# A change to a kernel

A Trainium2 kernel in Tile for eight cores. Each change is traced through the code before it is run; then its result is given, and at the end why.

## The inputs

From the reference program:

~~~python
kernel_name = 'mk_hybrid_d1_jaxref_r4_96247f'
~~~

The reference program's inputs, by name, type and shape, before any split over the cores:

~~~text
L0_attn_a_x: bfloat16 [16, 512, 256]
L0_attn_a_ln_gamma: bfloat16 [256]
L0_attn_a_ln_beta: bfloat16 [256]
L0_attn_a_Wq: bfloat16 [256, 256]
L0_attn_a_bq: bfloat16 [256]
L0_attn_a_Wk: bfloat16 [256, 256]
L0_attn_a_bk: bfloat16 [256]
L0_attn_a_Wv: bfloat16 [256, 256]
L0_attn_a_bv: bfloat16 [256]
L0_attn_a_Wo: bfloat16 [256, 256]
L0_attn_a_bo: bfloat16 [256]
L0_attn_b_Wq: bfloat16 [256, 256]
L0_attn_b_bq: bfloat16 [256]
L0_attn_b_Wk: bfloat16 [256, 256]
L0_attn_b_bk: bfloat16 [256]
L0_attn_b_Wv: bfloat16 [256, 256]
L0_attn_b_bv: bfloat16 [256]
L0_attn_b_Wo: bfloat16 [256, 256]
L0_attn_b_bo: bfloat16 [256]
L0_attn_b_pos_bias: bfloat16 [16, 1023]
L0_ffn_w_gate: bfloat16 [704, 256]
L0_ffn_w_up: bfloat16 [704, 256]
L0_ffn_w_down: bfloat16 [256, 704]
~~~

## The kernel

This version passes the check below. Parts that the changes do not touch are left out, as marked.

~~~python
import numpy as np
import ml_dtypes
import concourse.bass as bass
import concourse.tile as tile
from concourse import mybir
F32 = mybir.dt.float32
BF = mybir.dt.bfloat16
FP16 = mybir.dt.float16
U16 = mybir.dt.uint16
AF = mybir.ActivationFunctionType
ALU = mybir.AluOpType
AX = mybir.AxisListType
PSUM = bass.MemoryType.PSUM
D = 256
L = 512
# ... lines 16 to 18 left out
EPS = 1e-5
NEG = -1.0e9
PFX_A = "L0_attn_a_"
PFX_B = "L0_attn_b_"
# ... lines 23 to 26 left out
def _bf(a):
    return np.asarray(a, np.float32).astype(ml_dtypes.bfloat16)
def _consts():
    c = {}
    c["ident"] = _bf(np.eye(128))
    j64 = np.zeros((128, 64))
    for p in range(128):
        j64[p, 63 - p % 64] = 1.0
    c["j64"] = _bf(j64)
    neg = np.zeros((128, 2, 128))
    i64 = np.zeros((128, 64))
    for p in range(128):
        i64[p, p % 64] = 1.0
        for cc in range(2):
            neg[p, cc, : 64 * cc + p % 64] = NEG
    c["negm"] = _bf(neg.reshape(128, 256))
    c["i64"] = _bf(i64)
    dsel = np.zeros((128, 2, 4, 32))
    sel = np.zeros((128, 4, 2, 128))
    for q in range(4):
        for r in range(4):
            for cc in range(2):
                dsel[32 * r + 16, cc, q, cc * 16 + 4 * q + r] = 1.0
                sel[cc * 16 + 4 * q + r, q, cc, 32 * r : 32 * r + 16] = 1.0
    c["dsel"] = _bf(dsel.reshape(128, 256))
    c["sel"] = _bf(sel.reshape(128, 8 * 128))
    blk = np.zeros((128, 128))
    for p in range(128):
# ... lines 55 to 61 stand in the diff
    rope = np.concatenate([np.cos(fr).T[m], np.sin(fr).T[m]], axis=1).astype(np.float32)
# ... lines 63 to 87 stand in the diff
    nc = k.nc
# ... lines 89 to 159 stand in the diff
    return out
def prep_b(k, ins):
    nc, cp, sp = k.nc, k.const, k.prep
    k.wB = {}
    for n in ("Wq", "Wk", "Wv", "Wo"):
        t = sp.tile([128, 2, D], BF, name="rawB_" + n, tag="raw", bufs=4)
        src = ins[PFX_B + n]
        if n == "Wo":
            for kk in range(2):
                nc.sync.dma_start(
                    out=t[:, kk, :],
                    in_=src[:, :].rearrange("(b t) f -> t b f", t=16)[8 * kk : 8 * kk + 8],
                )
            tp = sp.tile([128, 2, 512], BF, name="padB_" + n, tag="wopad")
            nc.gpsimd.memset(tp[:], 0.0)
            for o in range(2):
                nc.gpsimd.tensor_copy(
                    tp[:, o, :].rearrange("p (h e) -> p h e", e=32)[:, :, 0:16], t[:, o, :].rearrange("p (h e) -> p h e", e=16)
                )
            nk = 4
        else:
            nc.sync.dma_start(out=t[:], in_=src[:, :].rearrange("(k p) f -> p k f", p=128))
            tp = sp.tile([128, 2, D], BF, name="permB_" + n, tag="perm")
            for o in range(2):
                nc.gpsimd.tensor_copy(tp[:, o, :].rearrange("p (t b) -> p t b", t=16), t[:, o, :].rearrange("p (b t) -> p t b", t=16))
            nk = 2
        pad = n in ("Wq", "Wk")
        wt = cp.tile([128, nk, 512 if pad else D], BF, name="wB_" + n)
        if pad:
            nc.gpsimd.memset(wt[:], 0.0)
# ... lines 190 to 196 stand in the diff
                    wt[:, kk, :].rearrange("p (h e) -> p h e", e=32)[:, :, 0:16], ps[:, kk, :].rearrange("p (h e) -> p h e", e=16)
                )
# ... lines 199 to 207 stand in the diff
    for i, n in enumerate(("bq", "bk")):
        pv = prow[:, i * 512 : (i + 1) * 512].rearrange("a (h e) -> a h e", e=32)
        nc.vector.tensor_copy(pv[:, :, 0:16], rows[:, i * D : (i + 1) * D].rearrange("a (h e) -> a h e", e=16))
        if n == "bk":
            nc.vector.memset(pv[:, :, 16:17], 1.0)
    k.bvB = cp.tile([1, D], BF, name="bvB")
    nc.sync.dma_start(out=k.bvB[:], in_=ins[PFX_B + "bv"][:].rearrange("(a f) -> a f", a=1))
# ... lines 215 to 221 stand in the diff
        t = cp.tile([128, 960], BF, name=f"T{c}")
        for g in range(2):
            src = bass.AP(base.tensor, base.offset + (4 * (c // 2) + c % 2 + 2 * g) * 1023, [[1, 64], [1, 960]])
            nc.sync.dma_start(out=t[64 * g : 64 * g + 64, :], in_=src)
        k.T.append(t)
def quant_w(k, src, P, C, N, nm):
    nc, sp = k.nc, k.prep
    nb = N // 16
    v = nc.vector
    ab = sp.tile([P, C, N], BF, name="qab" + nm)
    v.tensor_scalar(ab[:].bitcast(U16), src[:].bitcast(U16), 0x7FFF, None, ALU.bitwise_and)
    sc = sp.tile([P, C, nb], F32, name="qsc" + nm)
    v.tensor_reduce(sc[:], ab[:].rearrange("p c (b t) -> p c b t", t=16), AX.X, ALU.max)
    v.tensor_scalar(sc[:], sc[:], 1.0 / 6.0, 1e-12, ALU.mult, ALU.max)
    rs = sp.tile([P, C, nb], F32, name="qrs" + nm)
    v.reciprocal(rs[:], sc[:])
    v.tensor_scalar(rs[:], rs[:], 2.0**-14, None, ALU.mult)
    v.tensor_scalar(sc[:], sc[:], 2.0**14, None, ALU.mult)
    xs = sp.tile([P, C, N], FP16, name="qxs" + nm)
    out = sp.tile([P, C, N], BF, name="qout" + nm)
    for c in range(C):
        v.tensor_tensor(
            xs[:, c, :].rearrange("p (b t) -> p b t", t=16),
            src[:, c, :].rearrange("p (b t) -> p b t", t=16),
            rs[:, c, :].unsqueeze(2).to_broadcast([P, nb, 16]),
            ALU.mult,
        )
    q = ab[:].bitcast(U16)
    v.tensor_scalar(q, xs[:].bitcast(U16), -0.25, 1.0 / 512.0, ALU.add, ALU.mult)
    v.tensor_scalar(xs[:].bitcast(U16), q, 512.0, None, ALU.mult)
    for c in range(C):
        v.tensor_tensor(
            out[:, c, :].rearrange("p (t b) -> p b t", t=16),
            xs[:, c, :].rearrange("p (b t) -> p b t", t=16),
            sc[:, c, :].unsqueeze(2).to_broadcast([P, nb, 16]),
            ALU.mult,
        )
    return out
def load_ffn(k, ins):
    nc, sp = k.nc, k.prep
    pid = nc.sync.partition_id()
    k.rawgu = sp.tile([88, 2, D], BF, name="raw_gu")
    for w, n in enumerate(("gate", "up")):
        src = ins["L0_ffn_w_" + n][:, :].rearrange("(b c tt) f -> c tt b f", c=8, tt=2)
        for tt in range(2):
            nc.sync.dma_start(out=k.rawgu[tt * 44 : (tt + 1) * 44, w, :], in_=src[bass.ds(pid, 1), tt])
    k.rawd = sp.tile([32, 1, FF], BF, name="raw_d")
    src = ins["L0_ffn_w_down"][:, :].rearrange("(b c tt) f -> c tt b f", c=8, tt=2)
    for tt in range(2):
        nc.sync.dma_start(out=k.rawd[tt * 16 : (tt + 1) * 16, 0, :], in_=src[bass.ds(pid, 1), tt])
def prep_ffn(k):
    nc, cp, sp = k.nc, k.const, k.prep
# ... lines 274 to 282 stand in the diff
            o = w * 176 + kk * 88
            nc.tensor.transpose(ps[:, o : o + 88], qgu[:, w, kk * 128 : (kk + 1) * 128], k.ident[0:88, 0:88])
    for c in range(6):
        n = 128 if c < 5 else 64
# ... lines 287 to 296 stand in the diff
        inc = cc.remote_dma_broadcast_einops(k.wall[:], mine[:], remote_sem=recv, repeat="R p f -> S p R f")
        cc.wait_inc(recv, inc, acquire=[k.wall[:]])
def w_gu(k, w, kk, n0):
    o = w * 176 + kk * 88
    return k.wall[:, n0 // 88 : n0 // 88 + 4, o : o + 88]
def w_down(k, c, n):
    return k.wall[0:n, :, 352 + 32 * c : 384 + 32 * c]
# ... lines 304 to 316 stand in the diff
def transpose_in(k, src, xt, n0, eng):
    nc = k.nc
    n = src.shape[1]
# ... lines 320 to 326 stand in the diff
    else:
        nc.vector.tensor_copy(dst, ps[:])
def proj(k, xt, w, ch, name):
    nc = k.nc
    ps = mm_tile(k, [128, L], F32, name)
    for kk in range(2):
        nc.tensor.matmul(ps[:], lhsT=w[:, kk, ch * 128 : (ch + 1) * 128], rhs=xt[:, kk, :], start=kk == 0, stop=kk == 1)
    return ps
def proj_v(k, xt, wv, bv, vp):
    nc = k.nc
    for j in range(0, 4, 2):
        ps = mm_tile(k, [128, 2, D], F32, "pv")
        for jj in range(2):
            for kk in range(2):
                nc.tensor.matmul(
                    ps[:, jj, :],
                    lhsT=xt[:, kk, (j + jj) * 128 : (j + jj + 1) * 128],
                    rhs=wv[:, kk, :],
                    start=kk == 0,
                    stop=False,
                )
            nc.tensor.matmul(ps[:, jj, :], lhsT=k.ones[0:1, 0:128], rhs=bv[:], start=False, stop=True)
        nc.vector.tensor_copy(
            vp[:, j : j + 2, :].rearrange("p j (h e) -> p j h e", e=32)[:, :, :, 0:16],
            ps[:].rearrange("p j (h e) -> p j h e", e=16),
        )
def qk_a(k, st):
    nc = k.nc
    xt = st.xt
    q = k.work.tile([128, 2, L], BF, name="qA", tag="q")
    kt = k.work.tile([128, 4, 2, L], BF, name="kA", tag="k")
    kv = [kt[:, p] for p in range(4)]
    for ch in range(2):
        for i, n in enumerate(("Wq", "Wk")):
            p0 = proj(k, xt, k.wA[n], ch, "p0")
            t1 = k.work.tile([128, L], F32, name="rt1", tag="rt1")
            nc.vector.scalar_tensor_tensor(t1[:], p0[:], k.bA[:, 4 * i + ch : 4 * i + ch + 1], k.cosT, ALU.add, ALU.mult)
            p1 = proj(k, xt, k.wA[n + "r"], ch, "p1")
            t2 = k.work.tile([128, L], F32, name="rt2", tag="rt2")
            nc.vector.scalar_tensor_tensor(t2[:], p1[:], k.bA[:, 4 * i + 2 + ch : 4 * i + 3 + ch], k.sinT, ALU.add, ALU.mult)
            if n == "Wq":
                nc.gpsimd.tensor_tensor(q[:, ch, :], t1[:], t2[:], ALU.add)
            else:
                kr = k.work.tile([128, L], BF, name="kr", tag="kr")
# ... lines 371 to 377 stand in the diff
    xt = st.xt
    q = k.work.tile([128, 4, L], BF, name="qB", tag="q")
    kt = k.work.tile([128, 2, 4, L], BF, name="kB", tag="k")
    for c in range(4):
        p0 = mm_tile(k, [128, L], F32, "p0")
        for kk in range(2):
            nc.tensor.matmul(
                p0[:], lhsT=k.wB["Wq"][:, kk, c * 128 : (c + 1) * 128], rhs=xt[:, kk, :], start=kk == 0, stop=False, skip_group_check=True
# ... lines 386 to 399 stand in the diff
    nc = k.nc
    q0 = ih * HL
    if kind == "A":
        kc, qc = st.kv[2 * quad + p][:, ch], st.q[:, ch]
    else:
        kc, qc = st.kv[p][:, 2 * ch + quad], st.q[:, 2 * ch + quad]
    for c in range(2):
        for x in range(2):
            rows = slice(64 * x, 64 * x + 64)
            nc.tensor.matmul(
                s[64 * c : 64 * c + 64, x, i0:HL],
                lhsT=kc[rows, jb * 128 + 64 * c : jb * 128 + 64 * c + 64],
                rhs=qc[rows, q0 + i0 : q0 + HL],
                start=True,
                stop=kind == "A" and jb // 2 != ih,
                tile_position=(64 * x, 64 * c),
            )
    if kind == "A" and jb // 2 != ih:
        return
    for c in range(2):
        for x in range(2):
            rows = slice(64 * x, 64 * x + 64)
            if kind == "A":
                lhsT, rhs, w = k.i64[rows, :], k.negm[rows, 128 * c : 128 * c + 128], 128
            else:
                x0 = 448 - 128 * jb - 64 * c + q0
                lhsT, rhs, w = k.j64[rows, :], k.T[2 * (2 * ch + quad) + p][rows, x0 : x0 + HL], HL
            nc.tensor.matmul(
                s[64 * c : 64 * c + 64, x, i0 : i0 + w], lhsT=lhsT, rhs=rhs, start=False, stop=True, tile_position=(64 * x, 64 * c)
            )
def attention(k, kind, st, vp, ih):
    nc = k.nc
    nj = 2 * ih + 2 if kind == "A" else 4
    ob = k.work.tile([128, 4, HL], BF, name="ob", tag="ob")
    def pv(o, pt, ch, jb, i0):
        for quad in range(2):
            for r in range(4):
                h = ch * 8 + (4 * (r // 2) + 2 * quad + r % 2 if kind == "A" else 4 * quad + r)
                nc.tensor.matmul(
                    o[32 * r : 32 * r + 32, quad, i0:HL],
                    lhsT=vp[:, jb, 32 * h : 32 * h + 32],
                    rhs=pt[:, 4 * quad + r, i0:HL],
# ... lines 442 to 444 left out
                    skip_group_check=True,
                )
        if jb == nj - 1:
            nc.scalar.copy(ob[:, 2 * ch : 2 * ch + 2, :], o[:])
            if ch == 1:
                st.done[ih] = ob
    for ch in range(2):
        o = k.po.tile([128, 2, HL], F32, name="o")
        for jb in range(nj):
            i0 = max(0, jb * 128 - ih * HL) if kind == "A" else 0
            pt = k.ppool.tile([128, 8, HL], BF, name="pt")
            for quad in range(2):
                for p in range(2):
# ... lines 458 to 464 stand in the diff
                    k.pvq.append(lambda o=o, pt=pt, c=ch, j=jb, z=i0: pv(o, pt, c, j, z))
                yield
# ... lines 467 to 474 stand in the diff
    for c in range(2):
        for q in range(4):
            nc.tensor.matmul(den[:], lhsT=k.dsel[:, c, q, :], rhs=ob[:, q, c * 128 : (c + 1) * 128], start=n == 0, stop=n == 7)
            n += 1
# ... lines 479 to 484 stand in the diff
        for q in range(2):
            for c in range(2):
                nc.tensor.matmul(
# ... lines 488 to 500 stand in the diff
            nc.tensor.matmul(ps[:, i, :], lhsT=on[:, q, i * 128 : (i + 1) * 128], rhs=wo[:, q, :], start=q == 0, stop=False)
        nc.tensor.matmul(ps[:, i, :], lhsT=k.ones[0:1, 0:128], rhs=bo[:], start=False, stop=True)
# ... lines 503 to 533 stand in the diff
    st.res = k.resid.tile([128, 4, D], F32, name="resA", tag="r")
    for i in range(4):
        g.tensor_scalar(
            st.res[:, i, :].rearrange("p (t b) -> p t b", t=16),
            xin[:, i, :].rearrange("p (b t) -> p t b", t=16),
            r1[:, i : i + 1],
            nm[:, i : i + 1],
            ALU.mult,
            ALU.add,
        )
# ... lines 544 to 563 stand in the diff
    qp = k.qpool
    ab = qp.tile([128, n, width], BF, name="ab" + nm)
    nc.vector.tensor_scalar(ab[:].bitcast(U16), src[:].bitcast(U16), 0x7FFF, None, ALU.bitwise_and)
    wdt = width
    while wdt > nb:
        hf = wdt // 2
        nc.vector.tensor_tensor(ab[:, :, 0:hf], ab[:, :, 0:hf], ab[:, :, hf:wdt], ALU.max)
        wdt = hf
    sc = qp.tile([128, n, nb], F32, name="sc" + nm)
    nc.vector.tensor_scalar(sc[:], ab[:, :, 0:nb], post / 6.0, 1e-12, ALU.mult, ALU.max)
    rs = qp.tile([128, n, nb], F32, name="rs" + nm)
    nc.vector.reciprocal(rs[:], sc[:])
    rsb = qp.tile([128, n, nb], BF, name="rsb" + nm)
    nc.vector.tensor_scalar(rsb[:], rs[:], post * 2.0**-14, None, ALU.mult)
    scb = qp.tile([128, n, nb], BF, name="scb" + nm)
    nc.vector.tensor_scalar(scb[:], sc[:], 2.0**14, None, ALU.mult)
    xs = src[:].bitcast(FP16)
    def v4(t):
        return t.rearrange("p n (t b) -> p n t b", t=16)
    def bc(t):
        return t[:].unsqueeze(2).to_broadcast([128, n, 16, nb])
# ... lines 585 to 607 stand in the diff
            if tail:
                g = k.ps.tile([128, 2, L], F32, name="s")[:, 0, 0:352]
            else:
                g = mm_tile(k, [128, 352], F32, "g")[:, :]
            u = mm_tile(k, [128, 352], F32, "u")[:, :]
            for w, ps in ((0, g), (1, u)):
                for kk in range(2):
                    nc.tensor.matmul(
                        ps, lhsT=xt[:, kk, ii * 128 : (ii + 1) * 128], rhs=w_gu(k, w, kk, n0), start=kk == 0, stop=kk == 1
                    )
            if tail:
                sg = k.work.tile([128, 352], BF, name="sgt", tag="sg")
                nc.scalar.activation(sg[:], g, AF.Silu)
            else:
                th = k.work.tile([128, 352], F32, name="th", tag="th")
                nc.scalar.activation(th[:], g, AF.Tanh, scale=0.5)
# ... lines 624 to 669 stand in the diff
    k.tc, k.nc = tc, nc
    x = ins["L0_attn_a_x"]
# ... lines 672 to 678 stand in the diff
        tc.tile_pool(name="qpool", bufs=2) as k.qpool,
        tc.tile_pool(name="ps", bufs=2, space=PSUM) as k.ps,
        tc.tile_pool(name="po", bufs=1, space=PSUM) as k.po,
# ... lines 682 to 704 stand in the diff
            return t
        def epi_a(b, ih):
            if ih == 0:
                stage(b, "x1")
            yield from epilogue(k, st[b], ih, k.woA, k.boA, st[b].res, st[b].x1)
        def epi_b(b, ih):
            if ih == 0:
                stage(b, "x3")
            yield from epilogue(k, st[b], ih, k.wB["Wo"], k.boB, st[b].x2, st[b].x3)
        def ffn1(b, ih):
            if ih == 0:
                stage(b, "x2")
# ... lines 717 to 723 stand in the diff
                    d[:].rearrange("p (t b) -> p t b", t=16),
# ... lines 725 to 745 stand in the diff
    spans = ((0, 6), (6, 8))
    every = [nc.dram_tensor(f"every{n}", [128, 8, (b - a) * D], BF) for n, (a, b) in enumerate(spans)]
    def send(cc, n, sem):
        a, b = spans[n]
        mine = obf[:, a:b, :].rearrange("p i f -> p (i f)")
        return cc.remote_dma_broadcast_einops(every[n][:, :, :], mine, remote_sem=sem, repeat="R p f -> S p R f")
    def store(n):
        a, b = spans[n]
        for r in range(8):
            eng = nc.sync if r % 2 == 0 else nc.scalar
            eng.dma_start(out=o[r, :, a:b, :], in_=every[n][:, r, :].rearrange("p (i f) -> p i f", f=D))
    with tc.collective(replica_groups=[list(range(8))], shared_outs=[e[:, :, :] for e in every], sems=2) as cc:
        s0, s1 = cc.sems
        inc0 = send(cc, 0, s0)
        last()
        cc.wait_inc(s0, inc0, acquire=[every[0][:, :, :]])
        store(0)
        inc1 = send(cc, 1, s1)
        cc.wait_inc(s1, inc1, acquire=[every[1][:, :, :]])
        store(1)
~~~

## The check

Each version is built for the chip and then run in the instruction-level simulator with its race detector on. The run must end, and the outputs must be finite and agree with the reference within bounds. A version can fail by a data race, a semaphore race, a deadlock, NaN or inf, wrong values, a read of memory that it has not written, or a refusal by the build. The simulator fills memory that was never written with NaN and refuses most reads of bytes that still belong to an earlier tile. Tile gives a tile its slot at its first write; tiles of one tag take their slots in the order in which the code first writes them, while other ready work may be reordered; a deadlock over slots is found when the kernel is built. The race detector takes semaphore waits and drains, with what follows from them, as order. Queue order serves between TensorE's matmuls and transposes, except in the row-tile case below; on another engine it does not order a compute instruction's write after an earlier compute instruction's read, whatever the distance. It also counts as data races, when nothing orders them, two engines on one PSUM bank and 32-partition quadrant, reads included; two matmuls from different row tiles of one tiling mode into one bank and quadrant; and two Pool instructions in which different Q7 cores both read or both write the same 16 partitions, the cores being counted from each operand's start partition. A wait on an engine's compute instruction covers its earlier compute instructions. Most reads of SBUF or PSUM bytes last written under another tensor's name are refused, padding included.

## Change 1, to the kernel above

~~~diff
--- before.py
+++ after.py
@@ -55,7 +55,7 @@
         if p % 32 < 16:
             blk[p, p // 32 * 32 + 16] = -STAND_BETA * 4.0
     c["blk"] = _bf(blk)
-    c["ones"] = _bf(np.ones((128, L)))
+    c["ones"] = _bf(np.ones((128, 128)))
     inv = 1.0 / 10000.0 ** (np.arange(0, 16, 2, dtype=np.float32) / 16)
     fr = np.arange(L, dtype=np.float32)[:, None] * inv[None, :].astype(np.float32)
     m = (np.arange(128) % 16) // 2
@@ -63,25 +63,38 @@
     p = np.arange(128)
     masks = [(p // 16) % 4 == e for e in range(4)] + [(p // 32) % 2 == e for e in range(2)]
     masks = np.stack(masks, axis=1).astype(np.float32)
-    c["f32c"] = np.concatenate([rope, masks, -0.5 * np.ones((128, 4), np.float32)], axis=1)
+    c["rope"] = rope
+    c["small"] = np.concatenate([masks, -0.5 * np.ones((128, 4), np.float32)], axis=1)
     return c
 class Ctx:
     pass
 def load_consts(k):
     nc, cp = k.nc, k.const
     cs = _consts()
-    for name, arr in cs.items():
-        d = nc.inline_tensor(arr, name="cst_" + name)
-        t = cp.tile(list(arr.shape), F32 if arr.dtype == np.float32 else BF, name="c_" + name)
-        nc.scalar.dma_start(out=t[:], in_=d[:, :])
-        setattr(k, name, t)
-    k.dsel = k.dsel[:].rearrange("p (c q m) -> p c q m", c=2, q=4)
-    k.sel = k.sel[:].rearrange("p (q c m) -> p q c m", q=4, c=2)
-    k.cosT = k.f32c[:, 0:L]
-    k.sinT = k.f32c[:, L : 2 * L]
-    k.mA = [k.f32c[:, 2 * L + e : 2 * L + e + 1] for e in range(4)]
-    k.mB = [k.f32c[:, 2 * L + 4 + e : 2 * L + 5 + e] for e in range(2)]
-    k.mhalf = k.f32c[:, 2 * L + 6 : 2 * L + 10]
+    first = ("ident", "ones")
+    later = ("i64", "negm", "j64", "dsel", "sel", "blk")
+    for group, names in (("c0", first), ("c1", later)):
+        arr = np.concatenate([cs[n] for n in names], axis=1)
+        d = nc.inline_tensor(arr, name="cst_" + group)
+        t = cp.tile(list(arr.shape), BF, name=group)
+        k.loads[group] = lambda t=t, d=d: nc.scalar.dma_start(out=t[:], in_=d[:, :])
+        o = 0
+        for n in names:
+            w = cs[n].shape[1]
+            setattr(k, n, t[:, o : o + w])
+            o += w
+    for n in ("rope", "small"):
+        d = nc.inline_tensor(cs[n], name="cst_" + n)
+        t = cp.tile(list(cs[n].shape), F32, name=n)
+        k.loads[n] = lambda t=t, d=d: nc.scalar.dma_start(out=t[:], in_=d[:, :])
+        setattr(k, n, t)
+    k.dsel = k.dsel.rearrange("p (c q m) -> p c q m", c=2, q=4)
+    k.sel = k.sel.rearrange("p (q c m) -> p q c m", q=4, c=2)
+    k.cosT = k.rope[:, 0:L]
+    k.sinT = k.rope[:, L : 2 * L]
+    k.mA = [k.small[:, e : e + 1] for e in range(4)]
+    k.mB = [k.small[:, 4 + e : 5 + e] for e in range(2)]
+    k.mhalf = k.small[:, 6:10]
 def mm_tile(k, shape, dt, name):
     return k.pmm.tile(shape, dt, name=name, tag="mm")
 def row_to_col(k, dst_ap, row_ap):
@@ -89,71 +102,66 @@
     n = row_ap.shape[1] // 128
     ps = mm_tile(k, [128, n], F32, "r2c")
     for i in range(n):
-        nc.tensor.matmul(ps[:, i : i + 1], lhsT=row_ap[:, i * 128 : (i + 1) * 128], rhs=k.one32[:], start=True, stop=True)
+        nc.tensor.matmul(
+            ps[:, i : i + 1], lhsT=row_ap[:, i * 128 : (i + 1) * 128], rhs=k.ones[0:1, 0:1], start=True, stop=True
+        )
     nc.vector.tensor_copy(dst_ap, ps[:, :])
 def prep_a(k, ins):
     nc, cp, sp = k.nc, k.const, k.prep
-    w = {}
-    for n in ("Wq", "Wk", "Wv"):
-        t = sp.tile([128, 2, D], BF, name="raw_" + n, tag="raw", bufs=4)
-        nc.sync.dma_start(out=t[:], in_=ins[PFX_A + n][:, :].rearrange("(k p) o -> p k o", p=128))
-        w[n] = t
-    gam = sp.tile([128, 2], BF, name="gam")
-    bet = sp.tile([128, 2], BF, name="bet")
-    rows = sp.tile([1, 4 * D], BF, name="rowsA", tag="rows")
-    nc.scalar.dma_start(out=gam[:], in_=ins[PFX_A + "ln_gamma"][:].rearrange("(k p) -> p k", p=128))
-    nc.scalar.dma_start(out=bet[:], in_=ins[PFX_A + "ln_beta"][:].rearrange("(k p) -> p k", p=128))
-    for i, n in enumerate(("bq", "bk", "bv", "bo")):
-        nc.scalar.dma_start(out=rows[:, i * D : (i + 1) * D], in_=ins[PFX_A + n][:].rearrange("(a f) -> a f", a=1))
-    gam32 = sp.tile([128, 2], F32, name="gam32")
-    nc.vector.tensor_copy(gam32[:], gam[:])
-    k.one32 = cp.tile([1, 1], F32, name="one32")
-    nc.vector.memset(k.one32[:], 1.0)
     k.wA = {}
     for n in ("Wq", "Wk", "Wv"):
-        t = cp.tile([128, 2, D], BF, name="wA_" + n)
-        for kk in range(2):
-            if n == "Wq":
-                nc.vector.tensor_scalar(t[:, kk, :], w[n][:, kk, :], gam32[:, kk : kk + 1], 0.25, ALU.mult, ALU.mult)
-            else:
-                nc.vector.tensor_scalar(t[:, kk, :], w[n][:, kk, :], gam32[:, kk : kk + 1], None, ALU.mult)
-        k.wA[n] = t
-        if n != "Wv":
-            r = cp.tile([128, 2, D], BF, name="wAr_" + n)
-            tv = t[:].rearrange("p k (m two) -> p k m two", two=2)
-            rv = r[:].rearrange("p k (m two) -> p k m two", two=2)
-            nc.scalar.mul(rv[:, :, :, 0], tv[:, :, :, 1], -1.0)
-            nc.scalar.copy(rv[:, :, :, 1], tv[:, :, :, 0])
-            k.wA[n + "r"] = r
-    brow = sp.tile([1, 4 * D], F32, name="browA", tag="brow")
+        k.wA[n] = cp.tile([128, 2, D], BF, name="wA_" + n)
+    k.brow = sp.tile([1, 8, 128], BF, name="browA", tag="browA")
     k.bvA = cp.tile([1, D], BF, name="bvA")
-    for i, n in enumerate(("Wq", "Wk", "Wv")):
-        ps = mm_tile(k, [1, D], F32, "brow")
-        for kk in range(2):
-            nc.tensor.matmul(ps[:], lhsT=bet[:, kk : kk + 1], rhs=w[n][:, kk, :], start=kk == 0, stop=kk == 1)
-        if n == "Wv":
-            nc.vector.tensor_tensor(k.bvA[:], ps[:], rows[:, 2 * D : 3 * D], ALU.add)
-        else:
-            dst = brow[:, 2 * i * D : (2 * i + 1) * D]
-            rot = brow[:, (2 * i + 1) * D : (2 * i + 2) * D].rearrange("a (m two) -> a m two", two=2)
-            nc.vector.tensor_tensor(dst, ps[:], rows[:, i * D : (i + 1) * D], ALU.add)
-            if n == "Wq":
-                nc.vector.tensor_scalar(dst, dst, 0.25, None, ALU.mult)
-            dv = dst.rearrange("a (m two) -> a m two", two=2)
-            nc.vector.tensor_scalar(rot[:, :, 0], dv[:, :, 1], -1.0, None, ALU.mult)
-            nc.vector.tensor_copy(rot[:, :, 1], dv[:, :, 0])
-    k.bA = cp.tile([128, 8], F32, name="bA")
-    row_to_col(k, k.bA[:], brow[:, :])
+    k.gam = cp.tile([128, D], BF, name="gam")
+    k.bet = cp.tile([128, D], BF, name="bet")
+    def ld_w(n):
+        nc.sync.dma_start(out=k.wA[n][:], in_=ins[PFX_A + n][:, :].rearrange("(k p) o -> p k o", p=128))
+    def ld_row(dst, n):
+        nc.sync.dma_start(out=dst, in_=ins[PFX_A + n][:].rearrange("(a f) -> a f", a=1))
+    def ld_bcast(dst, n):
+        src = ins[PFX_A + n][:]
+        nc.scalar.dma_start(out=dst[:], in_=bass.AP(src.tensor, src.offset, [[0, 128], [1, D]]))
+    k.loads["small"]()
+    ld_bcast(k.gam, "ln_gamma")
+    ld_bcast(k.bet, "ln_beta")
+    k.loads["c0"]()
+    k.loads["rope"]()
+    for i, n in enumerate(("q", "k")):
+        ld_w("W" + n)
+        ld_row(k.brow[:, 4 * i : 4 * i + 2, :].rearrange("a c f -> a (c f)"), "b" + n)
+    ld_w("Wv")
+    ld_row(k.bvA[:], "bv")
+    k.loads["c1"]()
+def bias_a(k):
+    nc = k.nc
+    for n in ("Wq", "Wk"):
+        t = k.wA[n]
+        r = k.const.tile([128, 2, D], BF, name="wAr_" + n)
+        tv = t[:].rearrange("p k (m two) -> p k m two", two=2)
+        rv = r[:].rearrange("p k (m two) -> p k m two", two=2)
+        nc.scalar.mul(rv[:, :, :, 0], tv[:, :, :, 1], -1.0)
+        nc.gpsimd.tensor_copy(rv[:, :, :, 1], tv[:, :, :, 0])
+        k.wA[n + "r"] = r
+    v = k.brow[:].rearrange("a (i j c) (m two) -> a i j (c m) two", i=2, j=2, two=2)
+    nc.vector.tensor_scalar(v[:, :, 1, :, 0], v[:, :, 0, :, 1], -1.0, None, ALU.mult)
+    nc.vector.tensor_copy(v[:, :, 1, :, 1], v[:, :, 0, :, 0])
+    k.bA = k.const.tile([128, 8], F32, name="bA")
+    row_to_col(k, k.bA[:], k.brow[:].rearrange("a c f -> a (c f)"))
+def prep_wo(k, ins):
+    nc, cp, sp = k.nc, k.const, k.prep
     wo = sp.tile([128, 4, D], BF, name="raw_Wo", tag="wopad")
     nc.gpsimd.memset(wo[:], 0.0)
     src = ins[PFX_A + "Wo"][:, :].rearrange("(c x u p d) o -> x p d c u o", c=2, x=2, u=2, p=2)
     for r in range(4):
         for c in range(2):
             nc.sync.dma_start(out=wo[32 * r : 32 * r + 16, 2 * c : 2 * c + 2, :], in_=src[r // 2, r % 2][:, c])
+    bo = sp.tile([1, D], BF, name="rowboA")
+    nc.sync.dma_start(out=bo[:], in_=ins[PFX_A + "bo"][:].rearrange("(a f) -> a f", a=1))
     k.woA = cp.tile([128, 4, D], BF, name="woA")
     for q in range(4):
-        nc.scalar.copy(k.woA[:, q, :].rearrange("p (t b) -> p t b", t=16), wo[:, q, :].rearrange("p (b t) -> p t b", t=16))
-    k.boA = perm_row(k, "A", rows[:, 3 * D : 4 * D])
+        nc.gpsimd.tensor_copy(k.woA[:, q, :].rearrange("p (t b) -> p t b", t=16), wo[:, q, :].rearrange("p (b t) -> p t b", t=16))
+    k.boA = perm_row(k, "A", bo[:])
 def perm_row(k, tagn, row):
     out = k.const.tile([1, D], BF, name="bo" + tagn)
     k.nc.vector.tensor_copy(out[:].rearrange("a (t b) -> a t b", t=16), row.rearrange("a (b t) -> a t b", t=16))
@@ -190,7 +198,7 @@
         ps = mm_tile(k, [128, nk, D], BF, "wBt")
         for kk in range(nk):
             for o in range(2):
-                nc.tensor.transpose(ps[:, kk, o * 128 : (o + 1) * 128], tp[:, o, kk * 128 : (kk + 1) * 128], k.ident[:])
+                nc.tensor.transpose(ps[:, kk, o * 128 : (o + 1) * 128], tp[:, o, kk * 128 : (kk + 1) * 128], k.ident)
         if pad:
             for kk in range(2):
                 nc.vector.tensor_copy(
@@ -199,9 +207,9 @@
         else:
             nc.vector.tensor_copy(wt[:], ps[:])
         k.wB[n] = wt
-        yield
+        yield 0.4, 0.4, 1.0
     rows = sp.tile([1, 3 * D], BF, name="rowsB", tag="rowsB")
-    prow = sp.tile([1, 4 * D], F32, name="prowB", tag="brow")
+    prow = sp.tile([1, 4 * D], BF, name="prowB", tag="browB")
     nc.vector.memset(prow[:], 0.0)
     for i, n in enumerate(("bq", "bk", "bo")):
         nc.sync.dma_start(out=rows[:, i * D : (i + 1) * D], in_=ins[PFX_B + n][:].rearrange("(a f) -> a f", a=1))
@@ -215,7 +223,7 @@
     k.bB = cp.tile([128, 8], F32, name="bB")
     row_to_col(k, k.bB[:], prow[:, :])
     k.boB = perm_row(k, "B", rows[:, 2 * D : 3 * D])
-    yield
+    yield 0.4, 0.4, 1.0
     base = ins[PFX_B + "pos_bias"][:, :]
     k.T = []
     for c in range(8):
@@ -274,9 +282,9 @@
     mine = sp.tile([128, 544], BF, name="wmine")
     nc.gpsimd.memset(mine[:, 512:544], 0.0)
     qgu = quant_w(k, k.rawgu, 88, 2, D, "gu")
-    yield
+    yield 0.4, 0.4, 1.0
     qd = quant_w(k, k.rawd, 32, 1, FF, "d")
-    yield
+    yield 0.4, 0.4, 1.0
     ps = mm_tile(k, [128, 544], BF, "wt")
     for w in range(2):
         for kk in range(2):
@@ -287,10 +295,10 @@
         nc.tensor.transpose(ps[0:n, 352 + 32 * c : 384 + 32 * c], qd[:, 0, c * 128 : c * 128 + n], k.ident[0:32, 0:32])
     nc.scalar.copy(mine[:, 0:512], ps[:, 0:512])
     nc.scalar.copy(mine[0:64, 512:544], ps[0:64, 512:544])
-    yield
+    yield 0.4, 0.4, 1.0
     k.wall = cp.tile([128, 8, 544], BF, name="wall")
     share_weights(k, mine)
-    yield
+    yield 0.4, 0.4, 1.0
 def share_weights(k, mine):
     with k.tc.collective(replica_groups=[list(range(8))], shared_outs=[k.wall[:]], sems=1) as cc:
         (recv,) = cc.sems
@@ -304,13 +312,13 @@
 def ln_stats(k, tiles):
     nc = k.nc
     n = len(tiles)
-    st = k.small.tile([128, n, 6], F32, name="bnst")
-    mv = k.small.tile([128, n, 2], F32, name="bnmv")
+    st = k.sm.tile([128, n, 6], F32, name="bnst")
+    mv = k.sm.tile([128, n, 2], F32, name="bnmv")
     for i in range(n):
         nc.vector.bn_stats(st[:, i, :], tiles[i])
         nc.vector.bn_aggr(mv[:, i, :], st[:, i, :])
-    ve = k.small.tile([128, n], F32, name="bnve")
-    rstd = k.small.tile([128, n], F32, name="bnrs")
+    ve = k.sm.tile([128, n], F32, name="bnve")
+    rstd = k.sm.tile([128, n], F32, name="bnrs")
     nc.gpsimd.tensor_scalar(ve[:], mv[:, :, 1], EPS, None, ALU.add)
     nc.gpsimd.tensor_tensor(rstd[:], ve[:], k.mhalf[:, 0:n], ALU.pow)
     return mv, rstd
@@ -320,7 +328,7 @@
     ps = mm_tile(k, [128, 2, n * 128], BF, "tin")
     for i in range(n):
         for kk in range(2):
-            nc.tensor.transpose(ps[:, kk, i * 128 : (i + 1) * 128], src[:, i, kk * 128 : (kk + 1) * 128], k.ident[:])
+            nc.tensor.transpose(ps[:, kk, i * 128 : (i + 1) * 128], src[:, i, kk * 128 : (kk + 1) * 128], k.ident)
     dst = xt[:, :, n0 * 128 : (n0 + n) * 128]
     if eng == "act":
         nc.scalar.copy(dst, ps[:])
@@ -371,7 +379,7 @@
                 nc.gpsimd.tensor_tensor(kr[:], t1[:], t2[:], ALU.add)
                 for p in range(4):
                     nc.vector.tensor_scalar(kv[p][:, ch, :], kr[:], k.mA[p], None, ALU.mult)
-            yield
+            yield 0.9, 1.4, 0.0
     st.q, st.kv = q, kv
 def qk_b(k, st):
     nc = k.nc
@@ -386,14 +394,15 @@
             )
         sq = k.work.tile([128, L], BF, name="sq", tag="sq")
         nc.scalar.activation(sq[:], p0[:], AF.Square, bias=k.bB[:, c : c + 1])
-        nc.tensor.matmul(p0[:], lhsT=k.blk[:], rhs=sq[:], start=False, stop=True, skip_group_check=True)
-        nc.vector.tensor_scalar(q[:, c, :], p0[:], k.bB[:, c : c + 1], 0.25, ALU.add, ALU.mult)
         p1 = proj(k, xt, k.wB["Wk"], c, "p1")
         kr = k.work.tile([128, L], BF, name="kr", tag="kr")
         nc.scalar.activation(kr[:], p1[:], AF.Identity, bias=k.bB[:, 4 + c : 5 + c])
         for p in range(2):
             nc.vector.tensor_scalar(kt[:, p, c, :], kr[:], k.mB[p], None, ALU.mult)
-        yield
+        yield 0.9, 0.0, 0.6
+        nc.tensor.matmul(p0[:], lhsT=k.blk, rhs=sq[:], start=False, stop=True, skip_group_check=True)
+        nc.vector.tensor_scalar(q[:, c, :], p0[:], k.bB[:, c : c + 1], 0.25, ALU.add, ALU.mult)
+        yield 0.3, 0.4, 0.0
     st.q, st.kv = q, [kt[:, p] for p in range(2)]
 HL = L // 2
 def scores(k, kind, st, s, ch, jb, ih, i0, quad, p):
@@ -458,7 +467,7 @@
                     s = k.ps.tile([128, 2, L], F32, name="s")
                     scores(k, kind, st, s, ch, jb, ih, i0, quad, p)
                     b = 4 * quad + p
-                    nc.scalar.activation(pt[:, b : b + 3 : 2, i0:HL], s[:, :, i0:HL], AF.Exp)
+                    nc.scalar.activation(pt[:, b : b + 3 : 2, i0:HL], s[:, :, i0:HL], AF.Exp, scale=0.25 if kind == "A" else 1.0)
                 if quad == 0 and k.pvq:
                     k.pvq.pop(0)()
                 if quad == 1:
@@ -467,8 +476,10 @@
 def flush(k):
     while k.pvq:
         k.pvq.pop(0)()
-def normalise(k, st, ih):
-    nc = k.nc
+def epilogue(k, st, ih, wo, bo, res, dst):
+    nc = k.nc
+    while st.done[ih] is None:
+        yield None
     ob = st.done[ih]
     den = mm_tile(k, [32, 128], F32, "den")
     n = 0
@@ -479,6 +490,7 @@
     rdb = k.work.tile([32, 128], BF, name="rdb", tag="rdb")
     with nc.allow_low_precision("bf16 softmax normaliser"):
         nc.vector.reciprocal(rdb[:], den[:])
+    yield 0.5, 0.9, 0.4
     on = k.work.tile([128, 4, HL], BF, name="on", tag="on")
     for ch in range(2):
         rb = mm_tile(k, [128, 2, HL], F32, "rb")
@@ -488,13 +500,7 @@
                     rb[:, q, c * 128 : (c + 1) * 128], lhsT=k.sel[0:32, 2 * ch + q, c, :], rhs=rdb[:], start=True, stop=True
                 )
         nc.vector.tensor_tensor(on[:, 2 * ch : 2 * ch + 2, :], ob[:, 2 * ch : 2 * ch + 2, :], rb[:], ALU.mult)
-    return on
-def epilogue(k, st, ih, wo, bo, res, dst):
-    nc = k.nc
-    while st.done[ih] is None:
-        yield
-    on = normalise(k, st, ih)
-    yield
+    yield 0.5, 1.2, 0.3
     ps = mm_tile(k, [128, 2, D], F32, "op")
     for i in range(2):
         for q in range(4):
@@ -503,31 +509,40 @@
     sl = slice(2 * ih, 2 * ih + 2)
     nc.vector.tensor_tensor(dst[:, sl, :], ps[:], res[:, sl, :], ALU.add)
     st.done[ih] = None
-    yield
 def pro_a(k, b, st):
     nc = k.nc
     xin = k.xin[b]
-    mv, rstd = ln_stats(k, [xin[:, i, :] for i in range(4)])
-    t = k.small.tile([128, 4], F32, name="lt")
-    r12 = k.small.tile([128, 4], F32, name="lr12")
-    r1 = k.small.tile([128, 4], F32, name="lr1")
-    nm = k.small.tile([128, 4], F32, name="lnm")
     g = nc.gpsimd
-    g.tensor_tensor(t[:], rstd[:], rstd[:], ALU.mult)
-    g.tensor_tensor(t[:], t[:], mv[:, :, 1], ALU.mult)
-    g.tensor_scalar(t[:], t[:], EPS, None, ALU.add)
+    sts = k.sm.tile([128, 4, 6], F32, name="bnst")
+    mv = k.sm.tile([128, 4, 2], F32, name="bnmv")
+    for i in range(4):
+        nc.vector.bn_stats(sts[:, i, :], xin[:, i, :])
+        nc.vector.bn_aggr(mv[:, i, :], sts[:, i, :])
+    t = k.sm.tile([128, 4], F32, name="lt")
+    r12 = k.sm.tile([128, 4], F32, name="lr12")
+    g.tensor_scalar(t[:], mv[:, :, 1], 1.0 + EPS, EPS * EPS, ALU.mult, ALU.add)
     g.tensor_tensor(r12[:], t[:], k.mhalf, ALU.pow)
-    g.tensor_tensor(r12[:], r12[:], rstd[:], ALU.mult)
+    xg = k.resid.tile([128, 4, D], F32, name="xgA", tag="r")
     xh = k.work.tile([128, 4, D], BF, name="xhA", tag="xh")
     for i in range(4):
-        nc.vector.tensor_scalar(xh[:, i, :], xin[:, i, :], mv[:, i, 0:1], r12[:, i : i + 1], ALU.subtract, ALU.mult)
-    yield
+        nc.vector.scalar_tensor_tensor(xg[:, i, :], xin[:, i, :], mv[:, i, 0:1], k.gam[:], ALU.subtract, ALU.mult)
+    for i in range(4):
+        nc.vector.scalar_tensor_tensor(xh[:, i, :], xg[:, i, :], r12[:, i : i + 1], k.bet[:], ALU.mult, ALU.add)
+    yield 0.0, 5.0, 1.5
     st.xt = k.work.tile([128, 2, L], BF, name="xtA", tag="xt")
     transpose_in(k, xh, st.xt, 0, "act")
-    yield
+    if b == 0:
+        bias_a(k)
+    yield 0.5, 0.0, 1.3
     yield from qk_a(k, st)
     proj_v(k, st.xt, k.wA["Wv"], k.bvA, k.vp[b])
-    yield
+    yield 1.0, 1.2, 0.2
+    ve = k.sm.tile([128, 4], F32, name="lve")
+    rstd = k.sm.tile([128, 4], F32, name="lrs")
+    r1 = k.sm.tile([128, 4], F32, name="lr1")
+    nm = k.sm.tile([128, 4], F32, name="lnm")
+    g.tensor_scalar(ve[:], mv[:, :, 1], EPS, None, ALU.add)
+    g.tensor_tensor(rstd[:], ve[:], k.mhalf, ALU.pow)
     g.tensor_scalar(r1[:], rstd[:], 1.0, None, ALU.add)
     g.tensor_tensor(nm[:], mv[:, :, 0], rstd[:], ALU.mult)
     g.tensor_scalar(nm[:], nm[:], -1.0, None, ALU.mult)
@@ -544,20 +559,24 @@
 def ln_perm(k, x, ih, nm):
     nc = k.nc
     mv, rstd = ln_stats(k, [x[:, 2 * ih + i, :] for i in range(2)])
-    xh = k.work.tile([128, 2, D], BF, name="xh" + nm, tag="xh2")
+    xh = k.work.tile([128, 2, D], BF, name="xh" + nm, tag="xh" + nm)
     for i in range(2):
         nc.vector.tensor_scalar(xh[:, i, :], x[:, 2 * ih + i, :], mv[:, i, 0:1], rstd[:, i : i + 1], ALU.subtract, ALU.mult)
     return xh
 def pro_b(k, b, st):
+    while not st.x2done[0]:
+        yield None
     st.xt = k.work.tile([128, 2, L], BF, name="xtB", tag="xt")
     for ih in range(2):
+        while not st.x2done[ih]:
+            yield None
         xh = ln_perm(k, st.x2, ih, "B")
-        yield
+        yield 0.0, 1.5, 1.6
         transpose_in(k, xh, st.xt, 2 * ih, "dve")
-        yield
+        yield 0.25, 0.3, 0.4
     yield from qk_b(k, st)
     proj_v(k, st.xt, k.wB["Wv"], k.bvB, k.vp[b])
-    yield
+    yield 1.0, 1.2, 0.0
 def quant_act(k, src, n, width, nm, post=1.0):
     nc = k.nc
     nb = width // 16
@@ -585,23 +604,16 @@
     nc.vector.tensor_tensor(v4(xs), v4(src[:]), bc(rsb), ALU.mult)
     nc.vector.tensor_scalar(src[:].bitcast(U16), src[:].bitcast(U16), MAGIC, MAGIC, ALU.add, ALU.subtract)
     xq = ab
-    for i in range(n):
-        nc.gpsimd.tensor_tensor(
-            xq[:, i, :].rearrange("p (t b) -> p t b", t=16),
-            xs[:, i, :].rearrange("p (t b) -> p t b", t=16),
-            scb[:, i, :].unsqueeze(1).to_broadcast([128, 16, nb]),
-            ALU.mult,
-        )
+    nc.vector.tensor_tensor(v4(xq[:]), v4(xs), bc(scb), ALU.mult)
     return xq
 def ffn_gen(k, x, ih, emit, tail=False):
     nc = k.nc
     xh = ln_perm(k, x, ih, "F")
-    yield
     xq = quant_act(k, xh, 2, D, "x")
-    yield
+    yield 0.7, 4.2, 1.8
     xt = k.work.tile([128, 2, HL], BF, name="xtF", tag="xtf")
     transpose_in(k, xq, xt, 0, "dve")
-    yield
+    yield 0.25, 0.35, 0.4
     h = k.qpool.tile([128, 2, FF], BF, name="h")
     for ii in range(2):
         for n0 in range(0, FF, 352):
@@ -624,46 +636,34 @@
                 sg = k.work.tile([128, 352], F32, name="sg", tag="sg")
                 nc.vector.scalar_tensor_tensor(sg[:], th[:], 1.0, g, ALU.add, ALU.mult)
             nc.vector.tensor_tensor(h[:, ii, n0 : n0 + 352], sg[:], u, ALU.mult)
-            yield
+            if ii == 0 or n0 == 0:
+                yield 0.65, 0.5 if tail else 0.9, 0.0
     hq = quant_act(k, h, 2, FF, "h", post=1.0 if tail else 0.5)
-    yield
+    yield 0.65, 4.8, 0.8
+    hts = []
     for ii in range(2):
         ps = mm_tile(k, [128, 6, 128], BF, "ht")
         for c in range(6):
             n = 128 if c < 5 else 64
-            nc.tensor.transpose(ps[0:n, c, :], hq[:, ii, c * 128 : c * 128 + n], k.ident[:])
-        ht = k.work.tile([128, 6, 128], BF, name="htT", tag="ht")
+            nc.tensor.transpose(ps[0:n, c, :], hq[:, ii, c * 128 : c * 128 + n], k.ident)
+        ht = k.work.tile([128, 6, 128], BF, name="htT", tag="ht", bufs=4)
         nc.scalar.copy(ht[:, 0:5, :], ps[:, 0:5, :])
         nc.scalar.copy(ht[0:64, 5, :], ps[0:64, 5, :])
-        yield
+        hts.append(ht)
+        yield 0.4, 0.0, 0.8 * ii
+    for ii, ht in enumerate(hts):
         d = mm_tile(k, [128, D], F32, "dn")
         for c in range(6):
             n = 128 if c < 5 else 64
             nc.tensor.matmul(d[:], lhsT=ht[0:n, c, :], rhs=w_down(k, c, n), start=c == 0, stop=c == 5)
         emit(2 * ih + ii, d)
-        yield
+        yield 0.7, 0.35, 0.0
 def run(gen):
     for _ in gen:
         pass
 def chain(*gens):
     for g in gens:
         yield from g
-def merge(main, n_main, other, n_other):
-    i = j = 0
-    live = True
-    for _ in main:
-        i += 1
-        while live and j * n_main < i * n_other:
-            try:
-                next(other)
-                j += 1
-            except StopIteration:
-                live = False
-    if live:
-        k = 0
-        for _ in other:
-            k += 1
-            assert k < 1000
 def kernel(tc, ins, outs):
     nc = tc.nc
     k = Ctx()
@@ -672,7 +672,7 @@
     with (
         tc.tile_pool(name="const", bufs=1) as k.const,
         tc.tile_pool(name="prep", bufs=1) as k.prep,
-        tc.tile_pool(name="small", bufs=3) as k.small,
+        tc.tile_pool(name="sm", bufs=3) as k.sm,
         tc.tile_pool(name="work", bufs=2) as k.work,
         tc.tile_pool(name="resid", bufs=5) as k.resid,
         tc.tile_pool(name="ppool", bufs=3) as k.ppool,
@@ -682,23 +682,27 @@
         tc.tile_pool(name="pmm", bufs=3, space=PSUM) as k.pmm,
     ):
         k.pvq = []
+        k.loads = {}
         k.xin = []
         for b in range(2):
-            t = k.const.tile([128, 4, D], BF, name=f"xin{b}")
-            nc.sync.dma_start(out=t[:], in_=x[b].rearrange("(i p) f -> p i f", p=128))
-            k.xin.append(t)
+            k.xin.append(k.const.tile([128, 4, D], BF, name=f"xin{b}"))
         load_consts(k)
+        def ld_x(b):
+            nc.sync.dma_start(out=k.xin[b][:], in_=x[b].rearrange("(i p) f -> p i f", p=128))
+        ld_x(0)
+        prep_a(k, ins)
+        ld_x(1)
+        load_ffn(k, ins)
         k.vp = []
         for b in range(2):
             t = k.const.tile([128, 4, 512], BF, name=f"vp{b}")
             nc.gpsimd.memset(t[:], 1.0)
             k.vp.append(t)
-        prep_a(k, ins)
-        load_ffn(k, ins)
         obf = k.const.tile([128, 8, D], BF, name="obf")
         st = [Ctx(), Ctx()]
         for s_ in st:
             s_.done = [None, None]
+            s_.x2done = [False, False]
         def stage(b, name):
             t = k.resid.tile([128, 4, D], F32, name=name, tag="r")
             setattr(st[b], name, t)
@@ -717,7 +721,8 @@
             def emit(i, d):
                 nc.vector.tensor_tensor(st[b].x2[:, i, :], d[:], st[b].x1[:, i, :], ALU.add)
             yield from ffn_gen(k, st[b].x1, ih, emit)
-        def ffn2(b, ih, tail=False):
+            st[b].x2done[ih] = True
+        def ffn2(b, ih):
             def emit(i, d):
                 nc.vector.tensor_tensor(
                     obf[:, 4 * b + i, :].rearrange("p (b t) -> p t b", t=16),
@@ -725,21 +730,90 @@
                     st[b].x3[:, i, :].rearrange("p (t b) -> p t b", t=16),
                     ALU.add,
                 )
-            yield from ffn_gen(k, st[b].x3, ih, emit, tail)
+            yield from ffn_gen(k, st[b].x3, ih, emit, b == 1 and ih == 1)
         def att(kind, b, ih):
             return attention(k, kind, st[b], k.vp[b], ih)
-        run(pro_a(k, 0, st[0]))
-        merge(att("A", 0, 0), 8, pro_a(k, 1, st[1]), 10)
-        merge(att("A", 0, 1), 16, chain(prep_ffn(k), epi_a(0, 0), prep_b(k, ins)), 14)
-        merge(att("A", 1, 0), 8, chain(epi_a(0, 1), ffn1(0, 0)), 16)
-        merge(att("A", 1, 1), 16, chain(ffn1(0, 1), pro_b(k, 0, st[0])), 22)
-        merge(att("B", 0, 0), 16, chain(epi_a(1, 0), epi_a(1, 1), ffn1(1, 0)), 20)
-        merge(att("B", 0, 1), 16, chain(ffn1(1, 1), pro_b(k, 1, st[1])), 22)
-        merge(att("B", 1, 0), 16, chain(epi_b(0, 0), epi_b(0, 1), ffn2(0, 0)), 20)
-        merge(att("B", 1, 1), 16, chain(ffn2(0, 1), epi_b(1, 0), ffn2(1, 0)), 30)
-        flush(k)
-        run(epi_b(1, 1))
-        gather(k, outs, obf, lambda: run(ffn2(1, 1, True)))
+        def half(epi, ffn, b, ih):
+            return chain(epi(b, ih), ffn(b, ih))
+        fa = [[Stream(half(epi_a, ffn1, b, ih), True) for ih in range(2)] for b in range(2)]
+        fb = [[Stream(half(epi_b, ffn2, b, ih), True) for ih in range(2)] for b in range(2)]
+        pb = [Stream(pro_b(k, b, st[b])) for b in range(2)]
+        prep = Stream(chain(prep_ffn(k), prep_b(k, ins)))
+        pa1 = Stream(pro_a(k, 1, st[1]))
+        with tc.manual_schedule(engines={mybir.EngineType.PE}):
+            run(pro_a(k, 0, st[0]))
+            prep_wo(k, ins)
+            sched = Sched(
+                k,
+                [
+                    (att("A", 0, 0), ()),
+                    (att("A", 0, 1), ()),
+                    (att("A", 1, 0), (pa1,)),
+                    (att("A", 1, 1), ()),
+                    (att("B", 0, 0), (prep, pb[0])),
+                    (att("B", 0, 1), ()),
+                    (att("B", 1, 0), (pb[1],)),
+                    (att("B", 1, 1), ()),
+                ],
+                [pa1, prep, *fa[0], pb[0], *fa[1], pb[1], *fb[0], *fb[1]],
+            )
+            sched.run()
+            flush(k)
+            sched.finish(fb[0])
+        gather(k, outs, obf, lambda: sched.finish(fb[1]))
+class Stream:
+    def __init__(self, gen, limited=False):
+        self.gen, self.limited = gen, limited
+        self.ready, self.done = 0.0, False
+class Sched:
+    MAIN_PE, MAIN_ACT = 0.65, 0.96
+    def __init__(self, k, mains, streams):
+        self.k, self.mains, self.streams = k, mains, streams
+        self.pe = self.dve = self.act = 0.0
+    def eligible(self):
+        out, limited = [], 0
+        for s in self.streams:
+            if s.done:
+                continue
+            if s.limited:
+                limited += 1
+                if limited > 2:
+                    continue
+            out.append(s)
+        return out
+    def step(self, s):
+        self.pe = max(self.pe, s.ready)
+        try:
+            r = next(s.gen)
+        except StopIteration:
+            s.done = True
+            return True
+        if r is None:
+            s.ready = self.pe + 0.5
+            return False
+        pe, dve, extra = r
+        self.pe += pe
+        if dve:
+            self.dve = max(self.pe, self.dve) + dve
+            s.ready = self.dve + extra
+        else:
+            s.ready = self.pe + extra
+        return True
+    def finish(self, needs):
+        idle = 0
+        while not all(s.done for s in needs):
+            s = min(self.eligible(), key=lambda s: s.ready)
+            idle = 0 if self.step(s) else idle + 1
+            assert idle < 100, "streams blocked"
+    def run(self):
+        for main, needs in self.mains:
+            self.finish(needs)
+            for _ in main:
+                self.pe = max(self.pe + self.MAIN_PE, self.act - self.MAIN_ACT)
+                self.act = max(self.act, self.pe) + self.MAIN_ACT
+                for s in self.eligible():
+                    if s.ready <= self.pe:
+                        self.step(s)
 def gather(k, outs, obf, last):
     nc, tc = k.nc, k.tc
     o = outs[0][:, :, :].rearrange("a (i p) f -> (a i) p f", p=128).rearrange("(r i) p f -> r p i f", r=8)
~~~

### Trace

1. Hunks in order.
- `_consts`: `ones` goes from 512 to 128 columns; `f32c` splits into `rope` and `small`.
- `load_consts`: packed tiles `c0`, `c1`, `rope`, `small`, with deferred loads in `k.loads`.
- `row_to_col`: rhs becomes `k.ones[0:1, 0:1]`.
- `prep_a`/`bias_a`/`prep_wo`: gamma and beta move onto the activations; bf16 `brow`; rotated weights built later; `wopad` and `browA` tags.
- `prep_b`, `prep_ffn`: yields carry costs; `prow` becomes bf16.
- `ln_stats`: pool `small` becomes `sm`.
- `qk_a`, `qk_b`: costs; in `qk_b`, `p0` (tag `mm`) stays open over a yield.
- `attention`: Exp `scale=0.25` for A.
- `epilogue`: absorbs `normalise`, polls with `yield None`.
- `pro_a`: new statistics, `xgA` under tag `r`.
- `ln_perm`, `pro_b`, `quant_act`, `ffn_gen`: separate `xh` tags, `x2done`, the dequantising multiply on VectorE, `ht` with `bufs=4`.
- `kernel`: load order, streams, `Sched`, PE manual order, and a new gather call.

2. Constants. `k.loads = {}` stands before `load_consts(k)`, and all four loads are called in `prep_a` ahead of the first compute. The pool is now `k.sm`, so `setattr(k, "small", t)` hides nothing. `sel` is 1024 wide and `dsel` 256, matching their rearranges. Visible uses of `ones` stop at column 128. This closes.

3. Does the algebra of A hold? The old factor was `(rstd²·v+eps)^-0.5·rstd`, which is `(v(1+eps)+eps²)^-0.5`; the new `t` is exactly that base. Beta is added in `xh`, so `bvA` and `brow` are the plain biases. The 0.25 that left Wq and bq returns in the Exp; −1e9·0.25 still masks.

Row 4i+2j+c of `brow`: the DMA writes j=0 and two VectorE instructions write j=1 with the sign rule of the old `rot`. c has stride 128 = 64·2, so `(c m)` merges. All eight rows are written before `row_to_col`. Closed.

4. PSUM slots under fixed PE order. `ps` takes 2×2 banks, `po` 1, `pmm` 3: eight. Can `p0` held over a yield block? Another stream needs at most `g` and `u` at once: 1+2 = 3. Two held `p0` would need `pb[0]` and `pb[1]` both in `qk_b`, but `(att("B", 0, 0), (prep, pb[0]))` ends `pb[0]` first, and `pb[1]` needs the last A output, whose final PV is popped only in B(0,0). Closed. The accumulation itself is safe: `p0` keeps its bank, so no other `first_mm` clears its bits.

5. SBUF slots. Tag `r`, 5 slots: first writes are xg0, res0, xg1, x1_0, res1, x2_0, x1_1, x2_1, x3_0, x3_1. x2_0 finds xg0 free; x1_1 sees at most res0, res1, x1_0, x2_0; x2_1 follows the last read of res0. `ht` has 4 slots for two limited streams of two tiles. `ob` has 2; the third (A(1,0), after ch 0) follows the read by the first epilogue. Closed.

6. Is `k.wall` set before `w_gu` is traced? Running `Sched` by hand: tick 1 gives pe 0.65, `pa1` ready 7.15, prep ready 7.05. Prep steps again at ticks 9, 10 and 12 and sets `k.wall` on the last. `fa[0][0]` enters its FFN statistics at tick 12 and reaches `w_gu` two steps later. Closed.

7. The end of the schedule. The old order finished `ffn2(1, 0)` in the last merge, so only `ffn2(1,1)` remained for `gather`. The new code has
`sched.finish(fb[0])`
`gather(k, outs, obf, lambda: sched.finish(fb[1]))`.
`fb` is indexed by b first, so `fb[0]` covers b=0, both halves: `obf` rows 0 to 3. Rows 4 and 5 come from `fb[1][0]`, through `obf[:, 4 * b + i, :]` with b=1, i=0,1.

In `gather`, `spans = ((0, 6), (6, 8))` and `inc0 = send(cc, 0, s0)` stands before `last()`. That send reads `obf[:, 0:6, :]`, rows 4 and 5 included. Is `fb[1][0]` nevertheless finished by then?

8. Timing of `fb[1][0]`. Its `done[0]` is set when the last PV of B(1,0) is popped, at the first tick of B(1,1) at the earliest. From its costs, with no contention: epilogue 1.8 + 2.0; LN and quantisation 6.7; transpose 1.0; three gate/up yields 4.65; quantisation 6.25; ht 0.4 + 1.2; down 2.1. That is about 26.

B(1,1) has 16 ticks. The clock gains the larger of 0.65 plus stream PE and about 0.96 per tick. Even charging the whole 6.75 of PE of this stream and as much for another, 10.4 + 13.5 is about 24, and a typical run is under 20. VectorE contention with `fb[0][1]` (about 15 per stream) lengthens the stream further, and the limit of two keeps it out until one half of b=0 is done.

9. Could `finish(fb[0])` carry it along? That call returns once both halves of b=0 are done. `fb[0][1]` can step from the start of B(1,0), some 16 ticks earlier, and has the same number of steps. It ends first, and nothing waits for `fb[1][0]`. So rows 4 and 5 are still unwritten in program order at `send(0)`.

10. Consequence. `obf` is a `const` tile with no memset; its writers are the `ffn2` emits only. The send therefore depends on rows 0 to 3 and reads 128 × 512 bf16 that no instruction has written. Tile orders the later emits after this read, not before it. Those bytes were never written, so they hold NaN.

11. Remaining places. `idle < 100`: blocked streams poll every 0.5, so a wait of about 11 with three blocked streams is some 66 polls; closed. `ld_bcast` repeats its source only, which the Trainium skill's DMA page allows. The `quant_act` multiply has SBUF operands on VectorE; closed.

12. Weighing. Everything found but step 7 closes. The first collective send reads `obf` rows 4 and 5 before `fb[1][0]` writes them, independent of runtime timing, since it is fixed by trace order. The forecast is a read of never-written memory.

Verdict before the run: it reads memory that it has not written, or goes out of bounds (chance of passing: 8 in 100).

### Result

The version read memory that it had not written, or went out of bounds.

~~~text
concourse.bass_interp.WorkerFailure: Worker process crashed during simulation: 5 (exit code 1), 6 (exit code 1)
Worker 5 raised RuntimeError: Attempt to read data for sbuf tensor obf_165 (id: 23) accessed memory that's partially uninitialized
(The other workers' errors are in this exception's `raised`, and on stderr.)
~~~

## Trying a fix

Steps 7 to 10 found it: `obf_165`, partially uninitialized, is the `obf` whose rows 4 and 5 the first send reads before `fb[1][0]` is finished. `sched.finish(fb[0])` set it off; it must wait for that stream too, leaving only `fb[1][1]` to overlap the send.

~~~diff
--- before.py
+++ after.py
@@ -760,5 +760,5 @@
             sched.run()
             flush(k)
-            sched.finish(fb[0])
+            sched.finish(fb[0] + fb[1][:1])
         gather(k, outs, obf, lambda: sched.finish(fb[1]))
 class Stream:
~~~

The three finished streams emit rows 0 to 5 before `send(cc, 0, s0)` is traced, and `sched.finish(fb[1])` completes rows 6 and 7 before the second send. The limit of two live streams is unchanged, so `mm` and `ht` need no more slots. More PE work falls inside the manual schedule, and wrong values or a race that the crash hid could still show. Neither is indicated by the printed code, so a pass is likely. Chance of passing: 85 in 100.

The patched version passed the check.

The run confirms that finishing `fb[1][0]` before the first send removes the read of unwritten `obf` bytes and that no other fault fails the check; the patched version was not run on a chip. The patch cures the fault. It restores the order that the old merge gave between rows 4 and 5 and the first send, and keeps the scheduler. `spans` in `gather` is another place to mend.

## Why change 1 failed

A send reads all the rows of its span, so each of them needs a writer traced before it. The guarantee comes only from the streams that `finish` names. Before the change, the merge of `att("B", 1, 1)` held `ffn2(1, 0)` and ran its second generator to the end, so its rows were written before `gather`.

A chip would be harmed too: by the code the broadcast and `store(0)` deliver those rows before they are computed, and nothing resends them (not run).

The trace in hindsight. The forecast was right. Steps 7 and 10 decided it: the span of six rows against a guarantee of four.

Step 8 is false in "even charging the whole 6.75 of PE of this stream and as much for another, 10.4 + 13.5 is about 24". The yields of one such stream sum to 0.5+0.5+0.7+0.25+3×0.65+0.65+0.4+0.4+0.7+0.7 = 6.75, so that sum stands, but the 10.4 uses 0.65 for each of 16 ticks, while the same step gives about 0.96 per tick when ACT binds. So 24 is not an upper bound: the looser bound 16 × 0.96 + 13.5 is about 29, which exceeds the 26 of the stream, and this comparison alone does not show that `fb[1][0]` is unfinished. The conclusion needed `fb[1][0]` to be unfinished at the first send, which `finish(fb[0])` does not prevent; the message and the pass of the patched version, which adds only that stream to the wait, settle that doubt.

The conclusions of steps 4 to 6 agree with the patched version, which passes with those lines unchanged.

To carry over. When a change moves work from a fixed order to a scheduler that finishes only named streams, compare the range each early send reads with the rows those streams are guaranteed to have written.
